# A change to a kernel

A Trainium2 kernel in raw Bass. Each change is traced through the code before it is run; then its result is given, and at the end why.

## The inputs

From the reference program:

~~~python
kernel_name = 'mk_seq_postln_d1_jaxref_r4_a7640d'
_drawn_inputs = setup_inputs
def setup_inputs(seed: int=0):
    np.random.seed(seed)
    _w = jnp.asarray
    def _L0_attn_setup():
        import jax, jax.numpy as jnp
        import numpy as np
        B, S, D, H = (2, 512, 512, 16)
        HD = D // H
        key = jax.random.key(seed)
        kx, kq, kk, kv, ko = jax.random.split(key, 5)
        scale = 1.0 / np.sqrt(D)
        return {'x': jax.random.normal(kx, (B, S, D), dtype=jnp.float32), 'wq': jax.random.normal(kq, (D, D), dtype=jnp.float32) * scale, 'wk': jax.random.normal(kk, (D, D), dtype=jnp.float32) * scale, 'wv': jax.random.normal(kv, (D, D), dtype=jnp.float32) * scale, 'wo': jax.random.normal(ko, (D, D), dtype=jnp.float32) * scale}
    _L0_attn_in = _L0_attn_setup()
    def _L0_ffn_setup():
        import jax, jax.numpy as jnp
        import numpy as np
        RANK = 64
        SCALING = 1.0 / RANK
        TEMPERATURE = 1.0
        key = jax.random.key(seed)
        k_x, k_a, k_b, k_w = jax.random.split(key, 4)
        B_, S, D = (4, 512, 512)
        E, R, O = (8, RANK, 512)
        x = jax.random.normal(k_x, (B_, S, D), dtype=jnp.float32)
        A = jax.random.normal(k_a, (E, R, D), dtype=jnp.float32) * (1.0 / np.sqrt(D))
        Bw = jax.random.normal(k_b, (E, O, R), dtype=jnp.float32) * 0.02
        Wr = jax.random.normal(k_w, (E, D), dtype=jnp.float32) * (1.0 / np.sqrt(D))
        br = jnp.zeros((E,), dtype=jnp.float32)
        return {'x': x, 'A': A, 'B': Bw, 'Wr': Wr, 'br': br}
    _L0_ffn_in = _L0_ffn_setup()
    _d = {'L0_attn_x': _L0_attn_in['x'], 'L0_attn_wq': _L0_attn_in['wq'], 'L0_attn_wk': _L0_attn_in['wk'], 'L0_attn_wv': _L0_attn_in['wv'], 'L0_attn_wo': _L0_attn_in['wo'], 'L0_ffn_A': _L0_ffn_in['A'], 'L0_ffn_B': _L0_ffn_in['B'], 'L0_ffn_Wr': _L0_ffn_in['Wr'], 'L0_ffn_br': _L0_ffn_in['br']}
    _x0 = _d['L0_attn_x']
    _d['L0_attn_x'] = jax.random.normal(jax.random.fold_in(jax.random.key(seed), 1), (4, 1024, 512), dtype=_x0.dtype)
    del _x0
    return _d
def setup_inputs(seed=0):
    import zlib
    import numpy as np
    out = dict(_drawn_inputs(seed))
    spreads = {'L0_ffn_br': (0.0, 0.8)}
    factors = {'L0_ffn_A': 8.0, 'L0_ffn_B': 8.0, 'L0_ffn_Wr': 8.0}
    for name, (base, spread) in spreads.items():
        noise = np.random.default_rng([zlib.crc32(name.encode()), seed]).standard_normal(out[name].shape)
        drawn = base * np.exp(spread * noise) if base else spread * noise
        out[name] = jnp.asarray(drawn.astype(out[name].dtype))
    for name, factor in factors.items():
        out[name] = (out[name] * factor).astype(out[name].dtype)
    return out
~~~

## The kernel

This version passes the check below. Parts that the changes do not touch are left out, as marked.

~~~python
from contextlib import ExitStack
import concourse.bass as bass
from concourse import mybir
def build_attention_lora_moe_block(nc, xT, x, wqT, wkT, wvT, woT, aT, bT, wrT, br, out):
    f32, f32r = mybir.dt.float32, mybir.dt.float32r
    ALU, ACT, AX = mybir.AluOpType, mybir.ActivationFunctionType, mybir.AxisListType
    D, TOK = xT.shape
    B, S, _ = x.shape
    E = br.shape[1]
    R = aT.shape[1] // E
    HD = 32
    H = D // HD
    KT = D // 128
    KB = S // 128
    PAIRS = H // 2
    QUADS = H // 4
    UNITS = 2 * KB
    HALVES = 2 * UNITS
    SLOTS = B * PAIRS
    LAST = SLOTS - 1
    MAXES = 4 * KB
    ADDS = UNITS - 2
    KS = 3 * HD + 2
    NP, NMX = 6, 3
    LEAD = 4
    MAX_AHEAD = MAXES + 2 * LEAD
    EPS, SCALING = 1e-5, 1.0 / R
    K_HI, K_LO, Q_HI, Q_LO = range(4)
    QK_OF = ((0, 0), (1, 0), (0, 1), (1, 1))
    CHUNKS = {"qk": KT, "v": KT, "o": KT, "part": KT - 1, "h": KT, "z": KT, "t1": 1, "t2": 1, "lg": 1, "den": 1, "max_t": 1}
    WEIGHT = {"t1": 2, "t2": 2, "lg": 4, "den": 0, "max_t": 0}
    SEGMENTS = ((0, 10), (10, 26), (26, 32))
    def qks(b, first, n):
        return [("qk", 16 * b + first + m) for m in range(n)]
    def tiles(kind, b, first, n):
        return [(kind, KB * b + first + m) for m in range(n)]
# ... lines 37 to 39 left out
        def take(n):
            return [fill.pop(0) for _ in range(some[n])]
        at = KB * b
# ... lines 43 to 53 left out
    def spread(pieces, rooms):
        size = [WEIGHT.get(kind, 4 * CHUNKS[kind]) for kind, _ in pieces]
        total, spent, out, n = sum(size), 0, [], 0
        for room in range(len(rooms)):
            out.append([])
            until = total * sum(rooms[:room + 1]) / sum(rooms)
            while n < len(pieces) and (room + 1 == len(rooms) or spent + size[n] / 2 <= until):
                out[-1].append(pieces[n])
                spent += size[n]
                n += 1
        return out
    PLAN = {}
    for batch in range(B):
        at, final = PAIRS * batch, batch + 1 == B
# ... lines 68 to 81 left out
    OPENING = qks(0, 0, 4) + tiles("v", 0, 0, 8) + qks(0, 4, 2) + [("max_t", 0)] + qks(0, 6, 2)
    AT, ENDS = {}, {}
    ORDER = list(OPENING)
# ... lines 85 to 101 left out
    FIRST = KB * (B - 1)
    CLOSING = [("den", LAST)] + [("o", FIRST + t) for t in range(KB)]
    CLOSING += [("t1", FIRST), ("lg", FIRST), ("h", FIRST), ("t1", FIRST + 1), ("lg", FIRST + 1), ("h", FIRST + 1)]
    for t in range(KB):
# ... lines 106 to 109 left out
        if t + 2 < KB:
            CLOSING += [("lg", FIRST + t + 2), ("h", FIRST + t + 2)]
    def ends(half, kind):
        return [n for k, n in ENDS.get(half, ()) if k == kind]
    ctx = ExitStack()
    with ctx:
        def sb(name, shape, dt=f32):
            return ctx.enter_context(nc.sbuf_tensor(name, shape, dt))
        def ps(name):
            return ctx.enter_context(nc.psum_tensor(name, [128, 512], f32))
        def sem(name):
            return ctx.enter_context(nc.semaphore(name))
        qk_d = nc.dram_tensor("qk_parts", (B, 4, D, S), f32).ap()
        wqk_s = sb("wqk_s", [128, 2, 2, KT, 128])
        wv_s, wo_s, b_s = (sb(n, [128, KT, D]) for n in ("wv_s", "wo_s", "b_s"))
        a_s, wr_s, br_s = sb("a_s", [128, KT, E * R]), sb("wr_s", [128, KT, E]), sb("br_s", [128, E])
        xT_s = sb("xT_s", [128, KT, S])
        split = sb("split", [128, 2, 2, 512], f32r)
        stack0, stack1 = sb("stack0", [128, 3, 2, S], f32r), sb("stack1", [128, 2, 2, S], f32r)
        V, P, Psum = sb("V", [128, KB, D]), sb("P", [128, NP, S]), sb("Psum", [128, 2, 2, S])
        attT = sb("attT", [128, KT, S])
        pv_s, rden = sb("pv_s", [128, 512]), sb("rden", [128, 512])
        r = sb("r", [128, KB, D])
        yT, hm, hmT = sb("yT", [128, D]), sb("hm", [128, E * R]), sb("hmT", [128, E * R])
        mxc, mm = sb("mxc", [128, 2, MAXES]), sb("mm", [128, 2, KB])
        nm, mrow = sb("nm", [128, 2, 2, KB], f32r), sb("mrow", [32, 128], f32r)
        ident, ones, rank = sb("ident", [128, 128]), sb("ones", [128, 32]), sb("rank", [128, E])
        mhalf, mone, eps_s, settle = sb("mhalf", [128, 2]), sb("mone", [128, 2]), sb("eps_s", [128, 2]), sb("settle", [128, 1])
        stats, mv = sb("stats", [128, KB, 6]), sb("mv", [128, KB, 2])
        ve, nmean, rstd, nmr = sb("ve", [128, 2]), sb("nmean", [128, 2]), sb("rstd", [128, KB]), sb("nmr", [128, KB])
        lsb, lmax, nlmax = sb("lsb", [128, E]), sb("lmax", [128, 1]), sb("nlmax", [128, 1])
# ... lines 141 to 143 left out
        pv = ps("pv")
# ... lines 145 to 150 left out
        loaded0, loaded1 = [sem(f"loaded0_{i}") for i in range(3)], [sem(f"loaded1_{i}") for i in range(2)]
        m_loaded = sem("m_loaded")
        mx_ready, mx_done, comb_done = sem("mx_ready"), sem("mx_done"), sem("comb_done")
        mt_ready, mrow_done = sem("mt_ready"), sem("mrow_done")
        sc_ready, exp_done, pv_done, pv_copied = sem("sc_ready"), sem("exp_done"), sem("pv_done"), sem("pv_copied")
        add_done, den_done, den_copied = sem("add_done"), sem("den_done"), sem("den_copied")
        rden_done, norm_done = sem("rden_done"), sem("norm_done")
        part_ready, part_added, o_ready, o_added = sem("part_ready"), sem("part_added"), sem("o_ready"), sem("o_added")
        stats_done, mv_done, dev_step, nmr_done = sem("stats_done"), sem("mv_done"), sem("dev_step"), sem("nmr_done")
        y_done, t1_ready, yT_done = sem("y_done"), sem("t1_ready"), sem("yT_done")
        lg_ready, lg_copied, h_ready = sem("lg_ready"), sem("lg_copied"), sem("h_ready")
        nlmax_done, lexp_done, gate_step, hm_done = sem("nlmax_done"), sem("lexp_done"), sem("gate_step"), sem("hm_done")
        t2_ready, hmT_done, z_ready, z_added = sem("t2_ready"), sem("hmT_done"), sem("z_ready"), sem("z_added")
        out_done, out_stored = sem("out_done"), sem("out_stored")
        FREED_BY = {"qk": lo_done, "v": v_done, "o": o_added, "part": part_added, "h": hm_done, "z": z_added, "t1": yT_done,
                    "t2": hmT_done, "lg": lg_copied, "den": den_copied, "max_t": mrow_done}
        BANK, BEFORE = {}, {}
        for n, piece in enumerate(ORDER):
            BANK[piece], BEFORE[piece] = w[n % 2], ORDER[n - 2] if n > 1 else None
        ring = [w[len(ORDER) % 2], mx[0], mx[1], mx[2], sc[0], sc[1], w[1 - len(ORDER) % 2]]
        for n, piece in enumerate(CLOSING):
            late = CLOSING[n - 7] if n > 6 else ORDER[-2] if n == 0 else ORDER[-1] if n == 6 else None
            BANK["last", piece], BEFORE["last", piece] = ring[n % 7], late
        def stack(q, i):
            return (stack0[:, q % 3, :, :], stack1[:, q % 2, :, :])[i]
        def tokens(tensor, b, t, n):
            return tensor.rearrange("b s d -> (b s) d")[S * b + 128 * t:S * b + 128 * (t + n), :] \
                .rearrange("(t p) d -> p t d", p=128)
        x_tail = xT_s[:, :, :].rearrange("p k (a d) -> p (k a) d", d=D)
        def res(b):
            return x_tail if b + 1 == B else r[:, :, :]
        def den_half(s):
            return HALVES * (s + 1) + SEGMENTS[1][0]
        def norm_half(s):
            return HALVES * (s + 2) if s % PAIRS == 0 else den_half(s) + 8
        def adds_until(v):
            p, k = divmod(v, UNITS)
            return ADDS * p + (k if k < 2 else k - 2) + 1
        CONSTS = 4 + 3 + E
        block = ctx.enter_context(nc.Block())
        @block.sync
        def _(sp):
            xT_v = xT.rearrange("(k p) t -> p k t", p=128)
            def load_x(b, c):
                if b and c == 0:
                    sp.wait_ge(qk_ready, 16 * b)
                    sp.wait_ge(v_ready, KB * b)
                sp.dma_start(xT_s[:, :, 512 * c:512 * c + 512], xT_v[:, :, S * b + 512 * c:S * b + 512 * c + 512]) \
                    .then_inc(x_loaded[c], 16)
            def load_res(b):
                if b + 1 == B:
                    sp.wait_ge(qk_ready, 16 * B)
                    sp.wait_ge(v_ready, KB * B)
                elif b:
                    sp.wait_ge(out_stored, 64 * b)
                sp.dma_start(res(b), tokens(x, b, 0, KB)).then_inc(r_loaded, 16)
            def load_weights(j):
                if j > 1:
                    sp.wait_ge(qk_ready, 4 * (j - 1))
                g = j % QUADS
                for n, source in enumerate((wqT, wkT)):
                    sp.dma_start(wqk_s[:, j % 2, n, :, :],
                                 source.rearrange("(k p) n -> p k n", p=128)[:, :, 128 * g:128 * g + 128]) \
                        .then_inc(wqk_loaded[j % 2], 16)
            def store_qk(n):
                b, g, (kind, c) = n // 16, n % 16 // 4, QK_OF[n % 4]
                hi = (Q_HI, K_HI)[kind]
                sp.wait_ge(lo_done, n + 1)
                sp.dma_start(qk_d[b, hi:hi + 2, 128 * g:128 * g + 128, 512 * c:512 * c + 512].rearrange("l d t -> d l t"),
                             split[:, n % 2, :, :].bitcast(f32)).then_inc(qk_stored[n % 2], 16)
            def load_stack(q, i):
                b, h = q // PAIRS, 2 * (q % PAIRS) + i
                for stored in qk_stored:
                    sp.wait_ge(stored, 16 * (2 * (q // 2) + 2))
                free = q - (3, 2)[i]
                if free >= 0:
                    sp.wait_ge(sc_ready, HALVES * (free + 1))
                for n, (k_part, q_part) in enumerate(((K_HI, Q_HI), (K_LO, Q_HI), (K_HI, Q_LO))):
                    sp.dma_start(stack(q, i)[HD * n:HD * n + HD, :, :].bitcast(f32),
                                 qk_d[b, k_part:q_part + 1:q_part - k_part, HD * h:HD * h + HD, :].rearrange("s d t -> d s t")) \
                        .then_inc((loaded0[q % 3], loaded1[q % 2])[i], 16)
            def load_max(q):
                sp.wait_ge(mrow_done, q + 1)
                for i in range(2):
                    sp.dma_start(stack(q, i)[3 * HD:KS, 1, :].bitcast(f32).rearrange("a (r t) -> a r t", t=128),
                                 mrow[16 * i:16 * i + 16, :].bitcast(f32)).then_inc(m_loaded, 16)
            def store(b, g):
                sp.wait_ge(out_done, KB * b + 2 * g + 2)
                sp.dma_start(tokens(out, b, 2 * g, 2), res(b)[:, 2 * g:2 * g + 2, :]).then_inc(out_stored, 16)
            load_x(0, 0)
            load_x(0, 1)
# ... lines 242 to 252 left out
            for half in range(HALVES * SLOTS):
# ... lines 254 to 272 left out
                        load_res(b)
                if h == 16 and p == 7 and 0 < b < B - 1:
                    load_res(b)
                if h == SEGMENTS[2][0] + 1 and s < LAST:
                    load_max(s + 1)
            for g in range(KB // 2):
                store(B - 1, g)
            sp.wait_ge(out_stored, 64 * B)
        @block.gpsimd
        def _(pool):
            pool.dma_start(wv_s[:, :, :], wvT.rearrange("(k p) n -> p k n", p=128)).then_inc(wv_loaded, 16)
            for s, d in ((wo_s, woT), (a_s, aT), (b_s, bT), (wr_s, wrT)):
                pool.dma_start(s[:, :, :], d.rearrange("(k p) n -> p k n", p=128)).then_inc(tail_loaded, 16)
            pool.dma_start(br_s[:, :], br.to_broadcast([128, E])).then_inc(tail_loaded, 16)
            pool.memset(ident[:, :], 0.0).then_inc(ident_zero, 1)
            pool.wait_ge(ident_zero, 1)
            pool.affine_select(out=ident[:, :], in_=ident[:, :], compare_op=ALU.not_equal, fill=1.0,
                               base=0, pattern=[[-1, 128]], channel_multiplier=1).then_inc(const_ready, 1)
            pool.memset(mhalf[:, :], -0.5).then_inc(const_ready, 1)
            pool.memset(mone[:, :], -1.0).then_inc(const_ready, 1)
            pool.memset(eps_s[:, :], EPS).then_inc(const_ready, 1)
            pool.wait_ge(const_ready, CONSTS)
            def add(s, k):
                unit, i = UNITS * s + k, k % 2
                pool.wait_ge(exp_done, 2 * unit + 2)
                if k < 4:
                    if s > 1:
                        pool.wait_ge(den_done, s - 1)
                    pool.tensor_tensor(Psum[:, s % 2, i, :], P[:, (unit - 2) % NP, :], P[:, unit % NP, :],
                                       ALU.add).then_inc(add_done, 1)
                else:
                    pool.wait_ge(add_done, ADDS * s + k - 3)
                    pool.tensor_tensor(Psum[:, s % 2, i, :], Psum[:, s % 2, i, :], P[:, unit % NP, :],
                                       ALU.add).then_inc(add_done, 1)
            def deviation(group):
                g = slice(2 * (group % 4), 2 * (group % 4) + 2)
                pool.wait_ge(mv_done, group + 1)
                if group:
                    pool.wait_ge(nmr_done, group)
                pool.tensor_tensor(ve[:, :], mv[:, g, 1], eps_s[:, :], ALU.add).then_inc(dev_step, 1)
                pool.tensor_tensor(nmean[:, :], mv[:, g, 0], mone[:, :], ALU.mult).then_inc(dev_step, 1)
                pool.wait_ge(dev_step, 3 * group + 2)
                pool.tensor_tensor(rstd[:, g], ve[:, :], mhalf[:, :], ALU.pow).then_inc(dev_step, 1)
                pool.wait_ge(dev_step, 3 * group + 3)
                pool.tensor_tensor(nmr[:, g], nmean[:, :], rstd[:, g], ALU.mult).then_inc(nmr_done, 1)
            for half in range(HALVES * SLOTS):
                s, h = divmod(half, HALVES)
                for kind in ("o", "z"):
                    for n in ends(half - 2, kind):
                        if n % 2:
                            deviation(8 * (n // KB) + 4 * (kind == "z") + n % KB // 2)
                if h % 2 and h >= 4:
                    add(s, h // 2)
            for n in range(8):
                deviation(8 * (B - 1) + n)
        @block.tensor
        def _(pe):
            def begin(piece, last):
                late = BEFORE["last", piece] if last else BEFORE[piece]
                if late:
                    pe.wait_ge(FREED_BY[late[0]], late[1] + 1)
                return BANK["last", piece] if last else BANK[piece]
            def qk(n, kt, bank):
                (kind, c), j = QK_OF[n % 4], n // 4
                if kt == 0:
                    pe.wait_ge(x_loaded[c], 16 * (n // 16 + 1))
                    if n % 4 == 0:
                        pe.wait_ge(wqk_loaded[j % 2], 32 * (j // 2 + 1))
                done = pe.matmul(bank[:, :], wqk_s[:, j % 2, kind, kt, :], xT_s[:, kt, 512 * c:512 * c + 512],
                                 start=(kt == 0), stop=(kt == KT - 1))
                if kt == KT - 1:
                    done.then_inc(qk_ready, 1)
            def v(n, kt, bank):
                kb = n % KB
                if kt == 0:
                    pe.wait_ge(x_loaded[kb // 4], 16 * (n // KB + 1))
                    if n == 0:
                        pe.wait_ge(wv_loaded, 16)
                done = pe.matmul(bank[:, :], xT_s[:, kt, 128 * kb:128 * kb + 128], wv_s[:, kt, :],
                                 start=(kt == 0), stop=(kt == KT - 1))
                if kt == KT - 1:
                    done.then_inc(v_ready, 1)
            def o(n, kt, bank, only=False):
                t = n % KB
                if kt == 0 and n == 0:
                    pe.wait_ge(tail_loaded, 80)
                if t == 0:
                    pe.wait_ge(norm_done, 2 * PAIRS * (n // KB + 1))
                done = pe.matmul(bank[:, :], attT[:, kt, 128 * t:128 * t + 128], wo_s[:, kt, :],
                                 start=(kt == 0 or only), stop=(kt == KT - 1))
                if kt == KT - 1:
                    done.then_inc(o_ready, 1)
            def part(t, kt, bank):
                if t == 0 and kt == 0:
                    pe.wait_ge(norm_done, 2 * (SLOTS - 2))
                done = pe.matmul(bank[:, :], attT[:, kt, 128 * t:128 * t + 128], wo_s[:, kt, :],
                                 start=(kt == 0), stop=(kt == KT - 2))
                if kt == KT - 2:
                    done.then_inc(part_ready, 1)
            def t1(n, _, bank):
                pe.wait_ge(y_done, n + 1)
                for kt in range(KT):
                    done = pe.transpose(bank[:, 128 * kt:128 * kt + 128], res(n // KB)[:, n % KB, 128 * kt:128 * kt + 128], ident[:, :])
                done.then_inc(t1_ready, 1)
            def lg(n, _, bank):
                pe.wait_ge(yT_done, n + 1)
                for kt in range(KT):
                    done = pe.matmul(bank[:, 0:E], yT[:, 128 * kt:128 * kt + 128], wr_s[:, kt, :], start=(kt == 0), stop=(kt == KT - 1))
                done.then_inc(lg_ready, 1)
            def h(n, kt, bank):
                if kt == 0:
                    pe.wait_ge(yT_done, n + 1)
                done = pe.matmul(bank[:, :], yT[:, 128 * kt:128 * kt + 128], a_s[:, kt, :], start=(kt == 0), stop=(kt == KT - 1))
                if kt == KT - 1:
                    done.then_inc(h_ready, 1)
            def t2(n, _, bank):
                pe.wait_ge(hm_done, n + 1)
                for kt in range(KT):
                    done = pe.transpose(bank[:, 128 * kt:128 * kt + 128], hm[:, 128 * kt:128 * kt + 128], ident[:, :])
                done.then_inc(t2_ready, 1)
            def z(n, kt, bank):
                if kt == 0:
                    pe.wait_ge(hmT_done, n + 1)
                done = pe.matmul(bank[:, :], hmT[:, 128 * kt:128 * kt + 128], b_s[:, kt, :], start=(kt == 0), stop=(kt == KT - 1))
                if kt == KT - 1:
                    done.then_inc(z_ready, 1)
            def den(s, _, bank):
                pe.wait_ge(add_done, ADDS * (s + 1))
                for c in range(2):
                    for i in range(2):
                        at = HD * (2 * c + i)
                        done = pe.matmul(bank[at:at + HD, :], ones[:, :], Psum[:, s % 2, i, 512 * c:512 * c + 512],
                                         start=True, stop=True)
                done.then_inc(den_done, 1)
            def max_t(q, _, bank):
                pe.wait_ge(comb_done, 3 * (q + 1))
                pe.transpose(bank[0:32, 0:128], nm[:, :, :, :].rearrange("p i a c -> p (i a c)").bitcast(f32),
                             ident[:, :]).then_inc(mt_ready, 1)
            KIND = {"qk": qk, "v": v, "o": o, "part": part, "t1": t1, "lg": lg, "h": h, "t2": t2, "z": z, "den": den, "max_t": max_t}
            def max_item(g):
                q, m = divmod(g, MAXES)
                i, qb, c = m // (2 * KB), m // 2 % KB, m % 2
                if m % (2 * KB) == 0:
                    pe.wait_ge((loaded0[q % 3], loaded1[q % 2])[i], 48 * (q // (3, 2)[i] + 1))
                if g >= NMX:
                    pe.wait_ge(mx_done, g - NMX + 1)
                pe.matmul(mx[g % NMX][:, :], stack(q, i)[0:3 * HD, 1, 128 * qb:128 * qb + 128],
                          stack(q, i)[0:3 * HD, 0, 512 * c:512 * c + 512], start=True, stop=True).then_inc(mx_ready, 1)
            def score(unit, c):
                s, k = divmod(unit, UNITS)
                kb, i = k // 2, k % 2
                if k == 0 and c == 0:
                    pe.wait_ge(m_loaded, 32 * (s + 1))
                if unit:
                    pe.wait_ge(exp_done, 2 * unit + c - 1)
                pe.matmul(sc[c][:, :], stack(s, i)[0:KS, 0, 128 * kb:128 * kb + 128],
                          stack(s, i)[0:KS, 1, 512 * c:512 * c + 512], start=True, stop=True).then_inc(sc_ready, 1)
            def out_block(s, kb):
                pe.wait_ge(exp_done, 2 * (UNITS * s + 2 * kb + 2))
                if s % PAIRS == 0:
                    pe.wait_ge(v_done, KB * (s // PAIRS) + kb + 1)
                if kb == 0 and s:
                    pe.wait_ge(pv_copied, s)
                for c in range(2):
                    for i in range(2):
# ... lines 438 to 478 left out
        def _(act):
# ... lines 480 to 483 left out
            def exp(unit, c):
                if c == 0 and unit >= NP:
                    act.wait_ge(pv_done, (unit - NP) // 2 + 1)
                    act.wait_ge(add_done, adds_until(unit - NP))
                act.wait_ge(sc_ready, 2 * unit + c + 1)
                act.activation(P[:, unit % NP, 512 * c:512 * c + 512], sc[c][:, :], ACT.Exp).then_inc(exp_done, 1)
            def hi_part(n):
                act.wait_ge(qk_ready, n + 1)
                if n > 1:
                    act.wait_ge(qk_stored[n % 2], 16 * (n // 2))
                act.activation(split[:, n % 2, 0, :], BANK["qk", n][:, :], ACT.Copy).then_inc(hi_done, 1)
            def copy_v(n):
                act.wait_ge(v_ready, n + 1)
                if n >= KB:
                    act.wait_ge(pv_done, KB * (PAIRS * (n // KB) - 1) + n % KB + 1)
                act.activation(V[:, n % KB, :], BANK["v", n][:, :], ACT.Copy).then_inc(v_done, 1)
            def copy_out(s):
                act.wait_ge(pv_done, KB * (s + 1))
                if s:
                    act.wait_ge(norm_done, 2 * s)
                act.activation(pv_s[:, :], pv[:, :], ACT.Copy).then_inc(pv_copied, 1)
            def copy_den(s, bank):
                act.wait_ge(den_done, s + 1)
                if s:
                    act.wait_ge(norm_done, 2 * s)
                act.activation(rden[:, :], bank[:, :], ACT.Copy).then_inc(den_copied, 1)
            def copy_max(q):
                act.wait_ge(mt_ready, q + 1)
                if q:
                    act.wait_ge(m_loaded, 32 * q)
                act.activation(mrow[:, :], BANK["max_t", q][0:32, 0:128], ACT.Copy).then_inc(mrow_done, 1)
            def copy_yT(n, bank):
                act.wait_ge(t1_ready, n + 1)
                if n:
                    act.wait_ge(h_ready, n)
                act.activation(yT[:, :], bank[:, :], ACT.Copy).then_inc(yT_done, 1)
            def copy_hmT(n, bank):
                act.wait_ge(t2_ready, n + 1)
                if n:
                    act.wait_ge(z_ready, n)
                act.activation(hmT[:, :], bank[:, :], ACT.Copy).then_inc(hmT_done, 1)
            def softmax_sum(n):
                act.wait_ge(nlmax_done, n + 1)
                act.activation(lexp[:, :], lsb[:, :], ACT.Exp, bias=nlmax[:, :], accum_out=lsum[:, :]).then_inc(lexp_done, 1)
            def layer_norm(kind, n):
                b, t = divmod(n, KB)
                act.wait_ge(nmr_done, 8 * b + 4 * (kind == "z") + t // 2 + 1)
                act.activation(res(b)[:, t, :], res(b)[:, t, :], ACT.Identity, bias=nmr[:, t:t + 1],
                               scale=rstd[:, t:t + 1]).then_inc(out_done if kind == "z" else y_done, 1)
            for kind, n in OPENING:
                if kind == "qk":
# ... lines 535 to 584 left out
        def _(dve):
            def max_item(g):
                q, m = divmod(g, MAXES)
                dve.wait_ge(mx_ready, g + 1)
                dve.tensor_reduce(mxc[:, q % 2, m:m + 1], mx[g % NMX][:, :], AX.X, ALU.max).then_inc(mx_done, 1)
                if m == MAXES - 1:
                    dve.wait_ge(mx_done, g + 1)
                    dve.tensor_reduce(mm[:, :, :], mxc[:, q % 2, :].rearrange("p (i a c) -> p i a c", i=2, c=2), AX.X,
                                      ALU.max).then_inc(comb_done, 1)
                    if q:
                        dve.wait_ge(mt_ready, q)
                    dve.wait_ge(comb_done, 3 * q + 1)
                    dve.tensor_scalar(nm[:, :, 0, :], mm[:, :, :], -1.0, None, ALU.mult).then_inc(comb_done, 1)
                    dve.wait_ge(comb_done, 3 * q + 2)
                    dve.scalar_tensor_tensor(out=nm[:, :, 1, :], in0=mm[:, :, :], scalar=-1.0, in1=nm[:, :, 0, :].bitcast(f32),
                                             op0=ALU.mult, op1=ALU.subtract).then_inc(comb_done, 1)
            def lo_part(n):
                dve.wait_ge(hi_done, n + 1)
                dve.tensor_tensor(split[:, n % 2, 1, :], BANK["qk", n][:, :], split[:, n % 2, 0, :].bitcast(f32),
                                  ALU.subtract).then_inc(lo_done, 1)
            def reciprocal_piece(s, n):
                dve.wait_ge(den_copied, s + 1)
                dve.reciprocal(rden[:, 128 * n:128 * n + 128], rden[:, 128 * n:128 * n + 128]).then_inc(rden_done, 1)
            def normalise(s, c):
                b, p = divmod(s, PAIRS)
                dve.wait_ge(rden_done, 4 * s + 4)
                dve.wait_ge(pv_copied, s + 1)
                if p == 0 and b:
                    dve.wait_ge(o_ready, KB * b)
                dve.tensor_tensor(attT[64 * (p % 2):64 * (p % 2) + 64, p // 2, 512 * c:512 * c + 512],
                                  pv_s[64 * c:64 * c + 64, :], rden[64 * c:64 * c + 64, :], ALU.mult).then_inc(norm_done, 1)
            def statistics(kind, n):
                b, t = divmod(n, KB)
                at = 2 * KB * b + KB * (kind == "z") + t + 1
                dve.bn_stats(stats[:, t, :], res(b)[:, t, :]).then_inc(stats_done, 1)
                if t % 2:
                    dve.wait_ge(stats_done, at)
                    dve.memset(settle[:, :], 0.0)
                    dve.bn_aggr(mv[:, t - 1, :], stats[:, t - 1, :])
                    dve.bn_aggr(mv[:, t, :], stats[:, t, :]).then_inc(mv_done, 1)
            def add_part(t, bank):
                dve.wait_ge(r_loaded, 16 * B)
                dve.wait_ge(part_ready, t + 1)
                dve.tensor_tensor(res(B - 1)[:, t, :], bank[:, :], res(B - 1)[:, t, :], ALU.add).then_inc(part_added, 1)
            def add_attention(n, bank):
                b, t = divmod(n, KB)
                dve.wait_ge(r_loaded, 16 * (b + 1))
                dve.wait_ge(o_ready, n + 1)
                dve.tensor_tensor(res(b)[:, t, :], bank[:, :], res(b)[:, t, :], ALU.add).then_inc(o_added, 1)
                dve.wait_ge(o_added, n + 1)
                statistics("o", n)
            def add_experts(n, bank):
                b, t = divmod(n, KB)
                dve.wait_ge(z_ready, n + 1)
                dve.tensor_tensor(res(b)[:, t, :], bank[:, :], res(b)[:, t, :], ALU.add).then_inc(z_added, 1)
                dve.wait_ge(z_added, n + 1)
                statistics("z", n)
            def largest_logit(n, bank):
                at = 5 * n
                dve.wait_ge(lg_ready, n + 1)
                if n == 0:
                    dve.wait_ge(tail_loaded, 80)
                dve.tensor_tensor(lsb[:, :], bank[:, 0:E], br_s[:, :], ALU.add).then_inc(lg_copied, 1)
                dve.wait_ge(lg_copied, n + 1)
                dve.tensor_reduce(lmax[:, :], lsb[:, :], AX.X, ALU.max).then_inc(gate_step, 1)
                dve.wait_ge(gate_step, at + 1)
                dve.tensor_scalar(nlmax[:, :], lmax[:, :], -1.0, None, ALU.mult).then_inc(nlmax_done, 1)
            def gates(n):
                at = 5 * n
                dve.wait_ge(lexp_done, n + 1)
                dve.reciprocal(lrec[:, :], lsum[:, :]).then_inc(gate_step, 1)
                dve.scalar_tensor_tensor(out=eq[:, :], in0=lsb[:, :], scalar=lmax[:, :], in1=rank[:, :],
                                         op0=ALU.is_ge, op1=ALU.mult).then_inc(gate_step, 1)
                dve.wait_ge(gate_step, at + 3)
                dve.tensor_reduce(eqm[:, :], eq[:, :], AX.X, ALU.max).then_inc(gate_step, 1)
                dve.wait_ge(gate_step, at + 4)
                dve.tensor_scalar(gate[:, :], eq[:, :], eqm[:, :], lrec[:, :], ALU.is_equal,
                                  ALU.mult).then_inc(gate_step, 1)
            def masked(n, bank):
                dve.wait_ge(h_ready, n + 1)
                if n:
                    dve.wait_ge(t2_ready, n)
                dve.wait_ge(gate_step, 5 * n + 5)
                dve.scalar_tensor_tensor(out=hm[:, :].rearrange("p (e r) -> p e r", e=E),
                                         in0=bank[:, :].rearrange("p (e r) -> p e r", e=E), scalar=SCALING,
                                         in1=gate[:, :].unsqueeze(2).to_broadcast([128, E, R]),
                                         op0=ALU.mult, op1=ALU.mult).then_inc(hm_done, 1)
            dve.memset(stack0[3 * HD:KS, :, 0, :].bitcast(f32), 1.0).then_inc(const_ready, 1)
            dve.memset(stack1[3 * HD:KS, :, 0, :].bitcast(f32), 1.0).then_inc(const_ready, 1)
            dve.memset(ones[:, :], 1.0).then_inc(const_ready, 1)
            for e in range(E):
# ... lines 676 to 678 left out
            for kind, n in OPENING:
                if kind == "qk":
                    lo_part(n)
                if (kind == "v" and n >= 3) or (kind == "qk" and n >= 4):
                    for g in (next(early, None) for _ in range(2 * KT)):
                        if g is not None:
                            max_item(g)
            for half in range(HALVES * SLOTS):
                s, h = divmod(half, HALVES)
                if half + MAX_AHEAD < MAXES * SLOTS:
                    max_item(half + MAX_AHEAD)
                for kind, n in ENDS.get(half - 1, ()):
                    bank = BANK[kind, n]
                    if kind == "qk":
                        lo_part(n)
                    elif kind == "part":
                        add_part(n, bank)
                    elif kind == "o":
                        add_attention(n, bank)
# ... lines 698 to 702 left out
                        masked(n, bank)
                for n in ends(half - 3, "lg"):
                    gates(n)
                for late, piece in ((2, 0), (3, 1), (5, 2), (6, 3)):
                    if half - late - SEGMENTS[1][0] >= HALVES and (half - late - SEGMENTS[1][0]) % HALVES == 0:
                        reciprocal_piece(s - 1, piece)
                for back in (1, 2):
                    for c in range(2):
                        if s >= back and norm_half(s - back) + c == half:
                            normalise(s - back, c)
            for t in ends(HALVES * SLOTS - 1, "part"):
                add_part(t, BANK["part", t])
            for n in range(4):
                reciprocal_piece(LAST, n)
            for c in range(2):
                normalise(LAST, c)
            for kind, n in CLOSING:
                bank = BANK["last", (kind, n)]
                if kind == "o":
# ... lines 722 to 729 left out
def kernel(L0_attn_x, L0_attn_wq, L0_attn_wk, L0_attn_wv, L0_attn_wo, L0_ffn_A, L0_ffn_B, L0_ffn_Wr, L0_ffn_br):
# ... lines 731 to 749 left out
    args = [nc.dram_tensor(n, a.shape, mybir.dt.from_np(a.dtype), kind="ExternalInput").ap() for n, a in arrays.items()]
    out = nc.dram_tensor("out", x.shape, mybir.dt.float32, kind="ExternalOutput").ap()
# ... lines 752 to 755 left out
~~~

## The check

Each version is built for the chip and then run in the instruction-level simulator with its race detector on. The run must end, and the outputs must be finite and agree with the reference within bounds. A version can fail by a data race, a semaphore race, a deadlock, NaN or inf, wrong values, a read of memory that it has not written, or a refusal by the build. The simulator fills memory that was never written with NaN and refuses most reads of bytes that still belong to an earlier tile. The race detector takes semaphore waits and drains, with what follows from them, as order. Queue order serves between TensorE's matmuls and transposes, except in the row-tile case below; on another engine it does not order a compute instruction's write after an earlier compute instruction's read, whatever the distance. It also counts as data races, when nothing orders them, two engines on one PSUM bank and 32-partition quadrant, reads included; two matmuls from different row tiles of one tiling mode into one bank and quadrant; and two Pool instructions in which different Q7 cores both read or both write the same 16 partitions, the cores being counted from each operand's start partition. A wait on an engine's compute instruction covers its earlier compute instructions. Most reads of SBUF or PSUM bytes last written under another tensor's name are refused, padding included.

## Change 1, to the kernel above

~~~diff
--- before.py
+++ after.py
@@ -120,6 +120,7 @@
         def sem(name):
             return ctx.enter_context(nc.semaphore(name))
         qk_d = nc.dram_tensor("qk_parts", (B, 4, D, S), f32).ap()
+        den_d = nc.dram_tensor("den_parts", (SLOTS, 4, 512), f32).ap()
         wqk_s = sb("wqk_s", [128, 2, 2, KT, 128])
         wv_s, wo_s, b_s = (sb(n, [128, KT, D]) for n in ("wv_s", "wo_s", "b_s"))
         a_s, wr_s, br_s = sb("a_s", [128, KT, E * R]), sb("wr_s", [128, KT, E]), sb("br_s", [128, E])
@@ -128,11 +129,11 @@
         stack0, stack1 = sb("stack0", [128, 3, 2, S], f32r), sb("stack1", [128, 2, 2, S], f32r)
         V, P, Psum = sb("V", [128, KB, D]), sb("P", [128, NP, S]), sb("Psum", [128, 2, 2, S])
         attT = sb("attT", [128, KT, S])
-        pv_s, rden = sb("pv_s", [128, 512]), sb("rden", [128, 512])
+        pv_s, den_s, spread_s = sb("pv_s", [128, 2, 512]), sb("den_s", [128, 512]), sb("spread_s", [128, 16])
         r = sb("r", [128, KB, D])
         yT, hm, hmT = sb("yT", [128, D]), sb("hm", [128, E * R]), sb("hmT", [128, E * R])
         mxc, mm = sb("mxc", [128, 2, MAXES]), sb("mm", [128, 2, KB])
-        nm, mrow = sb("nm", [128, 2, 2, KB], f32r), sb("mrow", [32, 128], f32r)
+        mrow = sb("mrow", [2 * KB, 2, 128], f32r)
         ident, ones, rank = sb("ident", [128, 128]), sb("ones", [128, 32]), sb("rank", [128, E])
         mhalf, mone, eps_s, settle = sb("mhalf", [128, 2]), sb("mone", [128, 2]), sb("eps_s", [128, 2]), sb("settle", [128, 1])
         stats, mv = sb("stats", [128, KB, 6]), sb("mv", [128, KB, 2])
@@ -151,10 +152,11 @@
         loaded0, loaded1 = [sem(f"loaded0_{i}") for i in range(3)], [sem(f"loaded1_{i}") for i in range(2)]
         m_loaded = sem("m_loaded")
         mx_ready, mx_done, comb_done = sem("mx_ready"), sem("mx_done"), sem("comb_done")
-        mt_ready, mrow_done = sem("mt_ready"), sem("mrow_done")
+        mt_ready, mhi_done, mlo_done = sem("mt_ready"), sem("mhi_done"), sem("mlo_done")
         sc_ready, exp_done, pv_done, pv_copied = sem("sc_ready"), sem("exp_done"), sem("pv_done"), sem("pv_copied")
         add_done, den_done, den_copied = sem("add_done"), sem("den_done"), sem("den_copied")
-        rden_done, norm_done = sem("rden_done"), sem("norm_done")
+        den_spread, rec_done, rec_stored, rden_loaded = sem("den_spread"), sem("rec_done"), sem("rec_stored"), sem("rden_loaded")
+        norm_done = sem("norm_done")
         part_ready, part_added, o_ready, o_added = sem("part_ready"), sem("part_added"), sem("o_ready"), sem("o_added")
         stats_done, mv_done, dev_step, nmr_done = sem("stats_done"), sem("mv_done"), sem("dev_step"), sem("nmr_done")
         y_done, t1_ready, yT_done = sem("y_done"), sem("t1_ready"), sem("yT_done")
@@ -163,7 +165,7 @@
         t2_ready, hmT_done, z_ready, z_added = sem("t2_ready"), sem("hmT_done"), sem("z_ready"), sem("z_added")
         out_done, out_stored = sem("out_done"), sem("out_stored")
         FREED_BY = {"qk": lo_done, "v": v_done, "o": o_added, "part": part_added, "h": hm_done, "z": z_added, "t1": yT_done,
-                    "t2": hmT_done, "lg": lg_copied, "den": den_copied, "max_t": mrow_done}
+                    "t2": hmT_done, "lg": lg_copied, "den": den_copied, "max_t": mlo_done}
         BANK, BEFORE = {}, {}
         for n, piece in enumerate(ORDER):
             BANK[piece], BEFORE[piece] = w[n % 2], ORDER[n - 2] if n > 1 else None
@@ -182,7 +184,7 @@
         def den_half(s):
             return HALVES * (s + 1) + SEGMENTS[1][0]
         def norm_half(s):
-            return HALVES * (s + 2) if s % PAIRS == 0 else den_half(s) + 8
+            return HALVES * (s + 2) + 4 if s % PAIRS == 0 else den_half(s) + 8
         def adds_until(v):
             p, k = divmod(v, UNITS)
             return ADDS * p + (k if k < 2 else k - 2) + 1
@@ -230,10 +232,25 @@
                                  qk_d[b, k_part:q_part + 1:q_part - k_part, HD * h:HD * h + HD, :].rearrange("s d t -> d s t")) \
                         .then_inc((loaded0[q % 3], loaded1[q % 2])[i], 16)
             def load_max(q):
-                sp.wait_ge(mrow_done, q + 1)
+                sp.wait_ge(mlo_done, q + 1)
                 for i in range(2):
-                    sp.dma_start(stack(q, i)[3 * HD:KS, 1, :].bitcast(f32).rearrange("a (r t) -> a r t", t=128),
-                                 mrow[16 * i:16 * i + 16, :].bitcast(f32)).then_inc(m_loaded, 16)
+                    for a in range(2):
+                        sp.dma_start(stack(q, i)[3 * HD + a:3 * HD + a + 1, 1, :].bitcast(f32).rearrange("a (r t) -> a r t", t=128),
+                                     mrow[KB * i:KB * i + KB, a, :].bitcast(f32)).then_inc(m_loaded, 16)
+            def spread_den(s):
+                sp.wait_ge(den_copied, s + 1)
+                if s:
+                    sp.wait_ge(rec_done, s)
+                for j in range(4):
+                    sp.dma_start(spread_s[HD * j:HD * j + HD, :], den_s[HD * j:HD * j + 1, :].rearrange("a (r t) -> a r t", t=16)) \
+                        .then_inc(den_spread, 16)
+            def store_rec(s):
+                sp.wait_ge(rec_done, s + 1)
+                sp.dma_start(den_d[s].rearrange("j (r t) -> (j r) t", t=16), spread_s[:, :]).then_inc(rec_stored, 16)
+            def load_rden(s):
+                sp.wait_ge(rec_stored, 16 * (s + 1))
+                for j in range(4):
+                    sp.dma_start(den_s[HD * j:HD * j + HD, :], den_d[s, j:j + 1, :].to_broadcast([HD, 512])).then_inc(rden_loaded, 16)
             def store(b, g):
                 sp.wait_ge(out_done, KB * b + 2 * g + 2)
                 sp.dma_start(tokens(out, b, 2 * g, 2), res(b)[:, 2 * g:2 * g + 2, :]).then_inc(out_stored, 16)
@@ -273,6 +290,9 @@
                         load_res(b)
                 if h == 16 and p == 7 and 0 < b < B - 1:
                     load_res(b)
+                for after, job in ((1, spread_den), (3, store_rec), (4, load_rden)):
+                    if s and h == SEGMENTS[1][0] + after:
+                        job(s - 1)
                 if h == SEGMENTS[2][0] + 1 and s < LAST:
                     load_max(s + 1)
             for g in range(KB // 2):
@@ -315,14 +335,36 @@
                 pool.tensor_tensor(rstd[:, g], ve[:, :], mhalf[:, :], ALU.pow).then_inc(dev_step, 1)
                 pool.wait_ge(dev_step, 3 * group + 3)
                 pool.tensor_tensor(nmr[:, g], nmean[:, :], rstd[:, g], ALU.mult).then_inc(nmr_done, 1)
+            def normalise(s, added, deviations):
+                b, p = divmod(s, PAIRS)
+                pool.wait_ge(add_done, added)
+                if deviations:
+                    pool.wait_ge(nmr_done, deviations)
+                pool.wait_ge(rden_loaded, 64 * (s + 1))
+                pool.wait_ge(pv_copied, s + 1)
+                if p == 0 and b:
+                    pool.wait_ge(o_ready, KB * b)
+                for c in range(2):
+                    if c:
+                        pool.wait_ge(norm_done, 2 * s + 1)
+                    pool.tensor_tensor(attT[64 * (p % 2):64 * (p % 2) + 64, p // 2, 512 * c:512 * c + 512],
+                                       pv_s[64 * c:64 * c + 64, s % 2, :], den_s[64 * c:64 * c + 64, :],
+                                       ALU.mult).then_inc(norm_done, 1)
+                pool.wait_ge(norm_done, 2 * s + 2)
+            added = deviations = 0
             for half in range(HALVES * SLOTS):
                 s, h = divmod(half, HALVES)
                 for kind in ("o", "z"):
                     for n in ends(half - 2, kind):
                         if n % 2:
                             deviation(8 * (n // KB) + 4 * (kind == "z") + n % KB // 2)
+                            deviations += 1
+                for back in (1, 2):
+                    if s >= back and norm_half(s - back) == half:
+                        normalise(s - back, added, deviations)
                 if h % 2 and h >= 4:
                     add(s, h // 2)
+                    added += 1
             for n in range(8):
                 deviation(8 * (B - 1) + n)
         @block.tensor
@@ -405,9 +447,8 @@
                                          start=True, stop=True)
                 done.then_inc(den_done, 1)
             def max_t(q, _, bank):
-                pe.wait_ge(comb_done, 3 * (q + 1))
-                pe.transpose(bank[0:32, 0:128], nm[:, :, :, :].rearrange("p i a c -> p (i a c)").bitcast(f32),
-                             ident[:, :]).then_inc(mt_ready, 1)
+                pe.wait_ge(comb_done, q + 1)
+                pe.transpose(bank[0:2 * KB, 0:128], mm[:, :, :].rearrange("p i a -> p (i a)"), ident[:, :]).then_inc(mt_ready, 1)
             KIND = {"qk": qk, "v": v, "o": o, "part": part, "t1": t1, "lg": lg, "h": h, "t2": t2, "z": z, "den": den, "max_t": max_t}
             def max_item(g):
                 q, m = divmod(g, MAXES)
@@ -422,7 +463,7 @@
                 s, k = divmod(unit, UNITS)
                 kb, i = k // 2, k % 2
                 if k == 0 and c == 0:
-                    pe.wait_ge(m_loaded, 32 * (s + 1))
+                    pe.wait_ge(m_loaded, 64 * (s + 1))
                 if unit:
                     pe.wait_ge(exp_done, 2 * unit + c - 1)
                 pe.matmul(sc[c][:, :], stack(s, i)[0:KS, 0, 128 * kb:128 * kb + 128],
@@ -499,19 +540,19 @@
                 act.activation(V[:, n % KB, :], BANK["v", n][:, :], ACT.Copy).then_inc(v_done, 1)
             def copy_out(s):
                 act.wait_ge(pv_done, KB * (s + 1))
-                if s:
-                    act.wait_ge(norm_done, 2 * s)
-                act.activation(pv_s[:, :], pv[:, :], ACT.Copy).then_inc(pv_copied, 1)
+                if s > 1:
+                    act.wait_ge(norm_done, 2 * (s - 1))
+                act.activation(pv_s[:, s % 2, :], pv[:, :], ACT.Copy).then_inc(pv_copied, 1)
             def copy_den(s, bank):
                 act.wait_ge(den_done, s + 1)
                 if s:
                     act.wait_ge(norm_done, 2 * s)
-                act.activation(rden[:, :], bank[:, :], ACT.Copy).then_inc(den_copied, 1)
+                act.activation(den_s[:, :], bank[:, :], ACT.Copy).then_inc(den_copied, 1)
             def copy_max(q):
                 act.wait_ge(mt_ready, q + 1)
                 if q:
-                    act.wait_ge(m_loaded, 32 * q)
-                act.activation(mrow[:, :], BANK["max_t", q][0:32, 0:128], ACT.Copy).then_inc(mrow_done, 1)
+                    act.wait_ge(m_loaded, 64 * q)
+                act.activation(mrow[:, 0, :], BANK["max_t", q][0:2 * KB, 0:128], ACT.Copy).then_inc(mhi_done, 1)
             def copy_yT(n, bank):
                 act.wait_ge(t1_ready, n + 1)
                 if n:
@@ -589,30 +630,33 @@
                 dve.tensor_reduce(mxc[:, q % 2, m:m + 1], mx[g % NMX][:, :], AX.X, ALU.max).then_inc(mx_done, 1)
                 if m == MAXES - 1:
                     dve.wait_ge(mx_done, g + 1)
-                    dve.tensor_reduce(mm[:, :, :], mxc[:, q % 2, :].rearrange("p (i a c) -> p i a c", i=2, c=2), AX.X,
-                                      ALU.max).then_inc(comb_done, 1)
                     if q:
                         dve.wait_ge(mt_ready, q)
-                    dve.wait_ge(comb_done, 3 * q + 1)
-                    dve.tensor_scalar(nm[:, :, 0, :], mm[:, :, :], -1.0, None, ALU.mult).then_inc(comb_done, 1)
-                    dve.wait_ge(comb_done, 3 * q + 2)
-                    dve.scalar_tensor_tensor(out=nm[:, :, 1, :], in0=mm[:, :, :], scalar=-1.0, in1=nm[:, :, 0, :].bitcast(f32),
-                                             op0=ALU.mult, op1=ALU.subtract).then_inc(comb_done, 1)
+                    dve.tensor_reduce(mm[:, :, :], mxc[:, q % 2, :].rearrange("p (i a c) -> p i a c", i=2, c=2), AX.X,
+                                      ALU.max, negate=True).then_inc(comb_done, 1)
+            def max_lo(q):
+                dve.wait_ge(mhi_done, q + 1)
+                dve.tensor_tensor(mrow[:, 1, :], BANK["max_t", q][0:2 * KB, 0:128], mrow[:, 0, :].bitcast(f32),
+                                  ALU.subtract).then_inc(mlo_done, 1)
             def lo_part(n):
                 dve.wait_ge(hi_done, n + 1)
                 dve.tensor_tensor(split[:, n % 2, 1, :], BANK["qk", n][:, :], split[:, n % 2, 0, :].bitcast(f32),
                                   ALU.subtract).then_inc(lo_done, 1)
-            def reciprocal_piece(s, n):
-                dve.wait_ge(den_copied, s + 1)
-                dve.reciprocal(rden[:, 128 * n:128 * n + 128], rden[:, 128 * n:128 * n + 128]).then_inc(rden_done, 1)
-            def normalise(s, c):
-                b, p = divmod(s, PAIRS)
-                dve.wait_ge(rden_done, 4 * s + 4)
-                dve.wait_ge(pv_copied, s + 1)
-                if p == 0 and b:
-                    dve.wait_ge(o_ready, KB * b)
+            def reciprocal(s):
+                dve.wait_ge(den_spread, 64 * (s + 1))
+                if s:
+                    dve.wait_ge(rec_stored, 16 * s)
+                dve.reciprocal(spread_s[:, :], spread_s[:, :]).then_inc(rec_done, 1)
+            def last_normalise(c):
+                p = PAIRS - 1
+                dve.wait_ge(den_copied, SLOTS)
+                if c == 0:
+                    for n in range(4):
+                        dve.reciprocal(den_s[:, 128 * n:128 * n + 128], den_s[:, 128 * n:128 * n + 128]).then_inc(rec_done, 1)
+                    dve.wait_ge(rec_done, LAST + 4)
+                    dve.wait_ge(pv_copied, SLOTS)
                 dve.tensor_tensor(attT[64 * (p % 2):64 * (p % 2) + 64, p // 2, 512 * c:512 * c + 512],
-                                  pv_s[64 * c:64 * c + 64, :], rden[64 * c:64 * c + 64, :], ALU.mult).then_inc(norm_done, 1)
+                                  pv_s[64 * c:64 * c + 64, LAST % 2, :], den_s[64 * c:64 * c + 64, :], ALU.mult).then_inc(norm_done, 1)
             def statistics(kind, n):
                 b, t = divmod(n, KB)
                 at = 2 * KB * b + KB * (kind == "z") + t + 1
@@ -646,12 +690,12 @@
                     dve.wait_ge(tail_loaded, 80)
                 dve.tensor_tensor(lsb[:, :], bank[:, 0:E], br_s[:, :], ALU.add).then_inc(lg_copied, 1)
                 dve.wait_ge(lg_copied, n + 1)
+                dve.tensor_reduce(nlmax[:, :], lsb[:, :], AX.X, ALU.max, negate=True).then_inc(nlmax_done, 1)
                 dve.tensor_reduce(lmax[:, :], lsb[:, :], AX.X, ALU.max).then_inc(gate_step, 1)
-                dve.wait_ge(gate_step, at + 1)
-                dve.tensor_scalar(nlmax[:, :], lmax[:, :], -1.0, None, ALU.mult).then_inc(nlmax_done, 1)
             def gates(n):
                 at = 5 * n
                 dve.wait_ge(lexp_done, n + 1)
+                dve.wait_ge(gate_step, at + 1)
                 dve.reciprocal(lrec[:, :], lsum[:, :]).then_inc(gate_step, 1)
                 dve.scalar_tensor_tensor(out=eq[:, :], in0=lsb[:, :], scalar=lmax[:, :], in1=rank[:, :],
                                          op0=ALU.is_ge, op1=ALU.mult).then_inc(gate_step, 1)
@@ -679,6 +723,8 @@
             for kind, n in OPENING:
                 if kind == "qk":
                     lo_part(n)
+                if kind == "max_t":
+                    max_lo(n)
                 if (kind == "v" and n >= 3) or (kind == "qk" and n >= 4):
                     for g in (next(early, None) for _ in range(2 * KT)):
                         if g is not None:
@@ -687,6 +733,8 @@
                 s, h = divmod(half, HALVES)
                 if half + MAX_AHEAD < MAXES * SLOTS:
                     max_item(half + MAX_AHEAD)
+                for n in ends(half, "max_t"):
+                    max_lo(n)
                 for kind, n in ENDS.get(half - 1, ()):
                     bank = BANK[kind, n]
                     if kind == "qk":
@@ -703,19 +751,12 @@
                         masked(n, bank)
                 for n in ends(half - 3, "lg"):
                     gates(n)
-                for late, piece in ((2, 0), (3, 1), (5, 2), (6, 3)):
-                    if half - late - SEGMENTS[1][0] >= HALVES and (half - late - SEGMENTS[1][0]) % HALVES == 0:
-                        reciprocal_piece(s - 1, piece)
-                for back in (1, 2):
-                    for c in range(2):
-                        if s >= back and norm_half(s - back) + c == half:
-                            normalise(s - back, c)
+                if s and h == SEGMENTS[1][0] + 3:
+                    reciprocal(s - 1)
             for t in ends(HALVES * SLOTS - 1, "part"):
                 add_part(t, BANK["part", t])
-            for n in range(4):
-                reciprocal_piece(LAST, n)
             for c in range(2):
-                normalise(LAST, c)
+                last_normalise(c)
             for kind, n in CLOSING:
                 bank = BANK["last", (kind, n)]
                 if kind == "o":
~~~

### Trace

1. Diff in order:
- `den_d` in DRAM. `pv_s` doubled, `den_s` and `spread_s` for `rden`, `nm` dropped, `mrow` now [16, 2, 128].
- Semaphores `mhi_done`, `mlo_done`, `den_spread`, `rec_done`, `rec_stored`, `rden_loaded`. `max_t` is freed by `mlo_done`. `norm_half` is 4 later for pair 0.
- SP: four row DMAs in `load_max`; new `spread_den`, `store_rec`, `load_rden` at h = 11, 13, 14.
- Pool: takes `normalise`.
- PE: transposes `mm`; `m_loaded` counts 64.
- ACT: `copy_out`, `copy_den`, `copy_max` retargeted.
- DVE: negated reduces, `max_lo`, one small `reciprocal`, `last_normalise`; `gates` gains a wait.

2. Constants: B=4, S=1024, KB=8, PAIRS=8, SLOTS=32, LAST=31, HALVES=32, ADDS=14, MAX_AHEAD=40.

3. Space, bytes per partition. wqk 8192, wv/wo/b 24576, a 8192, wr+br 160, xT 16384, split 8192, stacks 40960, V 16384, P 24576, Psum 16384, attT 16384, pv_s 4096, den_s 2048, spread_s 64, r 16384, yT/hm/hmT 6144, mxc/mm/mrow 1344, ident/ones/rank 672, small printed ones about 404. The sum is near 211,540. Lines 141–143 are left out; the small gate tensors used later need roughly 110. The Trainium skill gives about 208 KiB usable, 212,992. So it fits, narrowly.

4. Does the maximum keep its value? The old order was max, then -1 times it, then hi and lo. Now `negate=True` yields the negated maximum in `mm` (taking negate as acting on the result), PE transposes 16 columns, ACT rounds hi into f32r `mrow[:, 0, :]`, and DVE writes `BANK - hi` into `mrow[:, 1, :]`. Row 8i+c of plane a goes to `stack(q, i)[96+a, 1, 128c:]`, where the old row 16i+8a+c went. The two halves sum to the same number.

5. Who protects `mxc` and `mm` now that the `comb_done` waits on DVE are gone? The reduce for q reads `mxc[:, q%2]`; slot q+2 rewrites it. Before that, DVE's reduce for q+1 executes `dve.wait_ge(mt_ready, q)` with q+1 in place of q, and `max_t(q)` waited `comb_done >= q+1`. That proves the read finished. The same wait covers PE's read of `mm` before its rewrite. The wait on `mx_done, g + 1` covers the reduce's inputs.

6. `mrow` reuse: ACT `copy_max(q)` waits `m_loaded >= 64q`, four DMAs of 16 for each earlier slot; `max_lo` follows through `mhi_done`. Could slot q+1's loads fill `score`'s wait for slot q? `load_max(q+1)` needs `mlo_done`, hence ACT having seen 64(q+1). The wait is met by complete loads only. PSUM reads by ACT and DVE of the bank are serial, and the bank is released at `mlo_done`.

7. Can `max_lo` deadlock? Opening: by `max_t` 0 five v pieces and qk 4, 5 have asked for 7×8 items, more than the 32 of slot 0. Later, item 32q+31 falls at half 32q-9, h=23, ahead of segment 26–32. `max_lo` sits before DVE's handling of `ENDS[half-1]`. If the piece two before `max_t` in ORDER ended in half-1 and is freed by DVE, a cycle would form. Lines 85–101 and PLAN are left out, so this placement cannot be settled here; pieces mostly have four chunks, so the piece between would usually put more distance there. ACT's place for `copy_max` is unprinted too. No printed line shows the cycle.

8. Denominator, s=0: `den` fills all 128 rows, ACT copies to `den_s`, SP waits `den_copied >= 1`. Four DMAs take row 32j, 512 values, to partitions 32j..32j+31 by 16, so every `spread_s` byte is written. DVE waits 64, inverts, increments `rec_done`. SP stores to `den_d[0]`, whose (j r) t view matches 32j+r, waits 16, and broadcasts into `den_s`. All spread reads ended before `rec_done`.
Middle, s=5: may `spread_den(5)` overwrite `spread_s` under `store_rec(4)`? It waits `den_copied >= 6` and `rec_done >= 5`, and SP earlier passed `load_rden(4)`'s `rec_stored >= 80`, so the store has landed. `copy_den(5)` waits `norm_done >= 10`, after Pool consumed slot 4. Last, s=30: 31 reciprocals in all.

9. Pool `normalise` uses operands starting at partition 64, where Q7 cores are counted from 64. The Trainium skill warns that Pool instructions do not order different cores. Before it, `add_done >= added` and `nmr_done >= deviations` cover earlier work: adds run at h=5,7..31, 14 per slot, matching `added`; deviations increment `nmr_done` once each. Between c=0 and c=1 there is `norm_done >= 2s+1`; afterwards `2s+2`. Any core remapping is fenced on both sides. Operands are all SBUF.

10. Placement: ordinary s normalises at slot s+1, h=18, after `load_rden` at 14. Pool has issued adds through h=17, k=8, so exp up to unit k=14 can proceed past DVE's h=13. Pair-0 slots normalise at slot s+2, h=4, before `copy_den(s+1)` near h=10 needs it. `copy_out(s+1)` waits only for norm of s-1, thanks to two `pv_s` planes. `o_ready >= 8b` was previously demanded at h=0, so a later place is no tighter. SP's lines 254–272 are left out.

11. End: s=30 normalises on Pool at half 32·31+18. `copy_den(31)` waits `norm_done >= 62`, so DVE's increments of the same semaphore come after all Pool ones. `rec_done >= LAST + 4` = 35 = 31+4. Plane LAST%2 = 1 agrees with `copy_out(31)`. PE needs 64, reached by DVE's two.

12. Gate: lmax is increment 5n+1, and `gates` waits for it before increment 5n+2, so counts match. `lsb` is rewritten only after `gates(n)`'s waits in the printed loop's order; `nlmax`'s RAW to ACT is `nlmax_done`. The closing calls are left out.

13. Nothing printed fails. The riskiest access is Pool's partition-64 operands, closed by `pool.wait_ge(add_done, added)`, the `nmr_done` wait and the two `norm_done` waits. The residual doubts are the unseen placement of `max_t` and the narrow SBUF margin. The forecast is a pass.

Verdict before the run: it passes the check (chance of passing: 77 in 100).

### Result

The version passed the check. It also gave the right result on a Trainium2 chip.

## Why change 1 passed

A near version failed with a data race:

~~~text
RaceCondition: Serialization hazard (Pool instruction with Q7 core 4 reading SBUF partitions 64-79 then Pool instruction with Q7 core 0 reading SBUF partitions 64-79): the earlier instruction is Pool instruction #44 and engine Pool is only synchronized with Pool instructions through #42 when the current instruction issues; two Q7 cores both reading, or both writing, the same 16 SBUF partitions at the same time can corrupt data and hang the Pool engine (seen on trn2 hardware). Make the Pool engine wait for the earlier instruction's completion before it issues the current one.
Earlier instruction:
[cut]
~~~

From that version to this one (the hunks that bear on the fault; one other is left out):

~~~diff
--- before.py
+++ after.py
@@ -336,6 +336,9 @@
                 pool.wait_ge(dev_step, 3 * group + 3)
                 pool.tensor_tensor(nmr[:, g], nmean[:, :], rstd[:, g], ALU.mult).then_inc(nmr_done, 1)
-            def normalise(s):
+            def normalise(s, added, deviations):
                 b, p = divmod(s, PAIRS)
+                pool.wait_ge(add_done, added)
+                if deviations:
+                    pool.wait_ge(nmr_done, deviations)
                 pool.wait_ge(rden_loaded, 64 * (s + 1))
                 pool.wait_ge(pv_copied, s + 1)
@@ -343,7 +346,11 @@
                     pool.wait_ge(o_ready, KB * b)
                 for c in range(2):
+                    if c:
+                        pool.wait_ge(norm_done, 2 * s + 1)
                     pool.tensor_tensor(attT[64 * (p % 2):64 * (p % 2) + 64, p // 2, 512 * c:512 * c + 512],
                                        pv_s[64 * c:64 * c + 64, s % 2, :], den_s[64 * c:64 * c + 64, :],
                                        ALU.mult).then_inc(norm_done, 1)
+                pool.wait_ge(norm_done, 2 * s + 2)
+            added = deviations = 0
             for half in range(HALVES * SLOTS):
                 s, h = divmod(half, HALVES)
@@ -352,9 +359,11 @@
                         if n % 2:
                             deviation(8 * (n // KB) + 4 * (kind == "z") + n % KB // 2)
+                            deviations += 1
                 for back in (1, 2):
                     if s >= back and norm_half(s - back) == half:
-                        normalise(s - back)
+                        normalise(s - back, added, deviations)
                 if h % 2 and h >= 4:
                     add(s, h // 2)
+                    added += 1
             for n in range(8):
                 deviation(8 * (B - 1) + n)
~~~

The easiest place to break was Pool's new `normalise`. Its c=1 multiply reads `pv_s[64 * c:64 * c + 64, s % 2, :]` from partition 64, so Q7 core 0 serves partitions 64–79, while a 128-partition add starting at 0 serves them with core 4. The message, which gives the deciding rule, names that pair: core 4 then core 0 reading 64–79, and it requires a completion wait between them. The Trainium skill likewise says consecutive Pool instructions are no barrier between cores.

The near version had neither `pool.wait_ge(add_done, added)` nor, between the two multiplies, `pool.wait_ge(norm_done, 2 * s + 1)`. Likely, instruction #44 is the last add before the first `normalise`, at half 68: 28 adds have been issued, and the 28th had waited only for `add_done` 26. The message's "through #42" fits that gap of two. At half 68 the c=0 multiply (s=0) has every operand at start 0, so the refused instruction is likely c=1.

Here `add_done` at `added`, and `nmr_done` at `deviations`, drain the earlier Pool work. For the c=1 multiply `pool.wait_ge(norm_done, 2 * s + 1)` also covers the add, because a wait on an engine's compute instruction covers its earlier compute instructions; where p is odd, the c=0 multiply writes `attT` from partition 64, and there only the waits ahead of `normalise` stand between it and the add. `pool.wait_ge(norm_done, 2 * s + 2)` does the same ahead of the next full-width add. No run removes any one of these four waits alone. The chip run gave the right result.

The trace in hindsight. The forecast was right. Step 9 decided it: it asked how cores are counted from partition 64, and closed the question with the `add_done`, `nmr_done` and `norm_done` waits. The near version's message confirms that a completion wait is needed between the add and the c=1 multiply; it does not tell the waits ahead of `normalise` from the one between the multiplies, and it does not test the one behind.

The result settles two doubts: the build accepted the space, narrow by step 3's sum, and no deadlock came from `max_lo` standing ahead of the `ENDS` loop. Steps 7, 10 and 12 rested partly on left-out lines: the place of `max_t` and `copy_max`, SP's loop, and the closing calls. Step 3 guessed roughly 110 bytes of unprinted tensors.

To carry over. When work on half the partitions moves to Pool, check every operand's start partition against the neighbouring Pool instructions, and look for a completion wait on both sides wherever different Q7 cores would read, or write, the same 16 partitions.
